# A change to a kernel

A Trainium2 kernel in raw Bass. Each change is traced through the code before it is run; then its result is given, and at the end why.

## The inputs

The reference program's inputs, by name, type and shape:

~~~text
r_dense_x: float32 [2048, 13]
r_cat_idx: int32 [2048, 26]
L0_rec_emb_table: float32 [26, 12500, 128]
L0_rec_Wd1: float32 [13, 512]
L0_rec_bd1: float32 [512]
L0_rec_Wd2: float32 [512, 256]
L0_rec_bd2: float32 [256]
L0_rec_Wdf: float32 [256, 128]
L0_rec_bdf: float32 [128]
L0_rec_Wt1: float32 [479, 1024]
L0_rec_bt1: float32 [1024]
L0_rec_Wt2: float32 [1024, 1024]
L0_rec_bt2: float32 [1024]
L0_rec_Wt3: float32 [1024, 512]
L0_rec_bt3: float32 [512]
L0_rec_Wt4: float32 [512, 256]
L0_rec_bt4: float32 [256]
L0_rec_Wo: float32 [256, 1]
L0_rec_bo: float32 [1]
~~~

## The kernel

This version passes the check below. Lines that stand in the diff are not repeated here, as marked.

~~~python
import numpy as np
import concourse.bass as bass
from concourse import mybir
from contextlib import ExitStack
F32 = mybir.dt.float32
F32R = mybir.dt.float32r
I32 = mybir.dt.int32
U32 = mybir.dt.uint32
ALU = mybir.AluOpType
ACT = mybir.ActivationFunctionType
P = 128
B, CONT, CATS, VOCAB, E = 2048, 13, 26, 12500, 128
FEATS = CATS + 1
PAIRS = FEATS * CATS // 2
CHUNK = 256
PARTS = [(c * CHUNK, CHUNK) for c in range(B // CHUNK)]
WIDE = 512
WIDE_PARTS = [(q * WIDE, WIDE) for q in range(B // WIDE)]
TILES = B // P
S = 4
GROUPS = P // S
UNIT = 16
J = 32
# ... lines 24 to 88 stand in the diff
            "dense": int(kind == "dense")}
COUNTS = [counts(s) for s in STEPS]
SO_FAR = [{k: sum(c[k] for c in COUNTS[:n]) for k in KINDS} for n in range(len(STEPS) + 1)]
TOTAL = SO_FAR[-1]
ACC_STEPS = [n for n, c in enumerate(COUNTS) if c["acc"]]
def t2_plan():
    held, used, slot_of, loads = [None] * T2_SLOTS, [-1] * T2_SLOTS, {}, []
# ... lines 96 to 101 stand in the diff
                loads.append((m, k, used[k]))
            k = held.index(m)
            used[k] = SO_FAR[n]["acc"]
            slot_of[n] = (k, sum(1 for one in loads if one[1] == k))
    return slot_of, loads
T2_SLOT, T2_LOADS = t2_plan()
def splits_by(acc):
    return SO_FAR[ACC_STEPS[acc] + 1]["split"]
def made_at(at, k):
    _, part, layer, _ = STEPS[at]
    for n in range(at - 1, -1, -1):
        s = STEPS[n]
        if s[1] != part:
            continue
        made = None
# ... lines 117 to 134 stand in the diff
        def sb(name, shape, dt=F32):
            return ctx.enter_context(nc.sbuf_tensor(name, shape, dt))
        def sem(name):
# ... lines 138 to 150 stand in the diff
        wt2 = sb("wt2", [P, T2_SLOTS, 2, 1024], F32R)
        eye = sb("eye", [P, P])
        bias = sb("bias", [P, BIASES])
# ... lines 154 to 176 stand in the diff
        low_w = sem("low_w")
        low_y = sem("low_y")
        low_dense = sem("low_dense")
        even_bank_read = sem("even_bank_read")
# ... lines 181 to 204 stand in the diff
            "t1": wt1, "t3": wt3, "t4": wt4,
        }
        t2_bits = wt2[:].rearrange("p k a n -> p k (a n)").bitcast(F32)
        t2_slots = [wt2[:, k].rearrange("p a (k n) -> p a k n", n=128) for k in range(T2_SLOTS)]
# ... lines 209 to 222 stand in the diff
                return P, None, dense[:, columns(step)], first
            if dst == "h4":
                return P, None, h4[:, m, :], first + m
            return P, [blocks_in(step, dst)[:, a, m, :] for a in range(2)], None, first + m
        def dense_made(part):
            n = max(n for n, s in enumerate(STEPS)
                    if s[0] == "strip" and s[2] == "df" and s[1][0] <= part[0])
            return SO_FAR[n + 1]["acc"]
        def bank_copies(kind, n, slot):
            if kind == "flip":
# ... lines 233 to 244 stand in the diff
                return t2_slots[m % T2_SLOTS][:, a]
            n = PIECE[layer][0]
            return weights[layer][:, a, :, m * n:(m + 1) * n]
# ... lines 248 to 292 stand in the diff
                           channel_multiplier=0).then_inc(first_row_set, 1)
            for t in range(TILES):
                if t < 2:
                    pool.wait_ge(cat_step, 4 * (t + 1))
                if t >= SLOTS:
                    pool.wait_ge(tile_flipped, t - SLOTS + 1)
                for c in range(CATS):
                    nc.gpsimd.indirect_dma_start(
                        gathered[:, t % SLOTS, c, :], None, table,
# ... lines 302 to 308 stand in the diff
                given, kept = cat[:, tiles], kept_rows[:, tiles]
                nc.vector.tensor_scalar(kept, given, 0.0, float(VOCAB), ALU.is_lt, ALU.mult).then_inc(cat_step, 1)
                dve.wait_ge(cat_step, 4 * n + 1)
                nc.vector.tensor_tensor(kept, given, kept, ALU.add).then_inc(cat_step, 1)
                dve.wait_ge(cat_step, 4 * n + 2)
# ... lines 314 to 341 stand in the diff
                    nc.vector.tensor_tensor(piece_target(number, 1), piece_raw(number),
                                            piece_target(number, 0).bitcast(F32), ALU.subtract).then_inc(low_w, 1)
                if kind in HALVES:
                    for g, n in enumerate(HALVES[kind][step[-1]]):
                        number = now["bank"] + g
                        if number % 2 == 0:
                            dve.wait_ge(bank_done, number + 1)
                            for to, given in bank_copies(kind, n, number % BANKS):
                                final_copy = nc.vector.tensor_copy(to, given)
                            final_copy.then_inc(even_bank_read, 1)
                if kind == "flip" and step[-1] == 1:
                    dve.wait_ge(bank_done, SO_FAR[at + 1]["bank"])
                    dve.wait_ge(acc_read, dense_made(step[1]))
                    nc.vector.tensor_copy(
                        feats[:, :, :, CATS].rearrange("p g s -> p s g"),
                        dense[:, columns(step)].rearrange("p (s t g) -> p t s g", s=S, g=GROUPS)[:, step[2]]
                    ).then_inc(tile_flipped, 1)
                if kind == "pair" and step[3] == 0:
                    dve.wait_ge(unit_done, now["unit"] + 1)
                    nc.vector.tensor_copy(unit_target(step[2], 0), products[0]).then_inc(even_unit_read, 1)
                if kind == "dense":
                    dve.wait_ge(high_dense, now["dense"] + 1)
                    nc.vector.tensor_tensor(x[:, 1, 3, :], dense[:, columns(step)],
                                            x[:, 0, 3, :].bitcast(F32), ALU.subtract).then_inc(low_dense, 1)
        @block.scalar
# ... lines 367 to 408 stand in the diff
                        number = now["bank"] + g
                        if number % 2 == 1:
                            act.wait_ge(bank_done, number + 1)
                            for to, given in bank_copies(kind, n, number % BANKS):
                                final_copy = nc.scalar.activation(to, given, ACT.Copy)
                            final_copy.then_inc(odd_bank_read, 1)
                if kind == "pair" and step[3] == 1:
                    act.wait_ge(unit_done, now["unit"] + 1)
                    nc.scalar.activation(unit_target(step[2], 1), products[1], ACT.Copy).then_inc(odd_unit_read, 1)
                if kind == "dense":
                    act.wait_ge(acc_read, dense_made(step[1]))
                    nc.scalar.activation(x[:, 0, 3, :], dense[:, columns(step)], ACT.Copy).then_inc(high_dense, 1)
        @block.tensor
        def _(pe):
# ... lines 423 to 462 stand in the diff
                if kind == "out":
# ... lines 464 to 470 stand in the diff
                    if kind == "flip":
                        tile = now["tile"]
                        pe.wait_ge(gather_in[tile % SLOTS], 16 * CATS * (tile // SLOTS + 1))
                    else:
                        pe.wait_ge(even_unit_read, upto(now["unit"], odd=False))
                        pe.wait_ge(odd_unit_read, upto(now["unit"], odd=True))
                    for g, n in enumerate(HALVES[kind][step[-1]]):
                        number = now["bank"] + g
                        if number >= BANKS:
# ... lines 480 to 488 stand in the diff
                    pe.wait_ge(tile_flipped, now["tile"])
                    pe.wait_ge(odd_bank_read, upto(now["bank"], odd=True))
                    if now["unit"] < 2:
                        pe.wait_ge(unit_zeroed, 1)
                    else:
                        pe.wait_ge((even_unit_read, odd_unit_read)[u], now["unit"] // 2)
                    for v in range(UNIT):
                        for s in range(S):
                            one = feats[:, u * UNIT + v, s, :]
                            mm = nc.tensor.matmul(unit[J * s:J * s + FEATS, u, v * CATS:(v + 1) * CATS],
# ... lines 499 to 512 stand in the diff
           L0_rec_bt3, L0_rec_Wt4, L0_rec_bt4, L0_rec_Wo, L0_rec_bo):
    import concourse.bacc as bacc
    from concourse.bass_utils import run_bass_kernel_spmd
    idx = np.asarray(r_cat_idx)
# ... lines 517 to 530 stand in the diff
    }
    given = {k: np.ascontiguousarray(v) for k, v in given.items()}
    nc = bacc.Bacc("TRN2", target_bir_lowering=False, num_devices=1)
    ap = {k: nc.dram_tensor(k, v.shape, mybir.dt.from_np(v.dtype), kind="ExternalInput").ap()
          for k, v in given.items()}
    out = nc.dram_tensor("out", (B, 1), F32, kind="ExternalOutput").ap()
    dlrm(nc, ap["xT"], ap["idx"], ap["table"], ap["ident"], ap["w1"],
         {k: ap["w_" + k] for k in LAYERS}, ap["biases"], ap["wo"], ap["bo"], out)
    r = run_bass_kernel_spmd(nc, [given], core_ids=[0])
    return r.results[0]["out"]
~~~

## The check

Each version is built for the chip and then run in the instruction-level simulator with its race detector on. The run must end, and the outputs must be finite and agree with the reference within bounds. A version can fail by a data race, a semaphore race, a deadlock, NaN or inf, wrong values, a read of memory that it has not written, or a refusal by the build. The simulator fills memory that was never written with NaN and refuses most reads of bytes that still belong to an earlier tile.

## Change 1, to the kernel above

~~~diff
--- before.py
+++ after.py
@@ -24,65 +24,98 @@
 BANKS = 4
 ACCS = 2
 SLOTS = 2
-FIRST_PAIR = [sum(FEATS - 1 - r for r in range(i)) for i in range(CATS)]
-PAIR_BLOCKS = [(r, min(P, PAIRS - r)) for r in range(0, PAIRS, P)]
-X_BLOCKS = PAIR_BLOCKS + [(PAIRS, E)]
+TWOS = CATS // 2
+LONG = 6
+WIDTH = [CATS - 2 * q for q in range(TWOS)]
+START = [sum(WIDTH[:q]) for q in range(TWOS)]
+HEAD, TAIL = START[LONG], sum(WIDTH[LONG:])
+ODD_TAIL = HEAD + 64
+COLUMNS = ODD_TAIL + TAIL
+X_HEIGHTS = [HEAD, HEAD, 64 + TAIL, E]
+def pair_of(block, row):
+    if block == 3:
+        return PAIRS + row
+    odd = block == 1 or (block == 2 and row >= 64)
+    at = row if block < 2 else HEAD + row - 64 * odd
+    if row >= X_HEIGHTS[block] or at >= HEAD + TAIL:
+        return PAIRS + E
+    q = max(q for q in range(TWOS) if START[q] <= at)
+    i, j = 2 * q + odd, 2 * q + 1 + at - START[q]
+    return sum(FEATS - 1 - r for r in range(i)) + j - i - 1 if j > i else PAIRS + E
+X_ROWS = [pair_of(block, row) for block in range(4) for row in range(P)]
 FLIPS = [list(range(c, min(c + 4, CATS))) for c in range(0, CATS, 4)]
-REGROUPS = [list(range(i, min(i + 4, CATS))) for i in range(0, CATS, 4)]
+REGROUPS = [list(range(q, min(q + 4, TWOS))) for q in range(0, TWOS, 4)]
 FULL = lambda n: [(k, P) for k in range(n)]
 LAYERS = {
     "d2": ("h1", "h2", FULL(4), 2, 4),
     "df": ("h2", "dense", FULL(2), 1, 6),
-    "t1": ("x", "h1", [(3, P)] + [(k, n) for k, (_, n) in enumerate(PAIR_BLOCKS)], 8, 7),
+    "t1": ("x", "h1", [(k, X_HEIGHTS[k]) for k in (3, 0, 1, 2)], 8, 7),
     "t2": ("h1", "h2", FULL(8), 8, 15),
     "t3": ("h2", "h1", FULL(8), 4, 23),
     "t4": ("h1", "h4", FULL(4), 2, 27),
 }
 BIASES = 29
-PIECE = {"d2": (256, 1), "df": (128, 1), "t1": (256, 4), "t3": (128, 4), "t4": (256, 1), "t2": (128, 8)}
+PIECE = {"d2": (256, 1), "df": (128, 1), "t1": (256, 4), "t4": (256, 1), "t3": (128, 4), "t2": (128, 8)}
 PIECES = [(layer, m) for layer, (_, n) in PIECE.items() for m in range(n)]
+T3_FIRST, T2_FIRST = PIECES.index(("t3", 0)), PIECES.index(("t2", 0))
 T2_SLOTS = 3
+RAWS = 2
 def strips_of(part, *layers):
     return [("strip", part, layer, m) for layer in layers for m in t2_order(part, layer)]
 def t2_order(part, layer):
     n = LAYERS[layer][3]
     back = layer == "t2" and part[0] // CHUNK % 2
     return reversed(range(n)) if back else range(n)
-def pieces(*which):
+def pieces(which):
     return [("piece", None, layer, m) for layer, m in which]
-def bottom(q):
-    part = WIDE_PARTS[q]
-    return [("spread", part, m) for m in range(4)] + strips_of(part, "d2", "df")
+def piece(layer, *which):
+    return pieces([(layer, m) for m in which or range(PIECE[layer][1])])
+def spreads(q):
+    return [("spread", WIDE_PARTS[q], m) for m in range(4)]
 def features(part, k):
     return [("flip", part, k, 0), ("flip", part, k, 1), ("pair", part, k, 0), ("pair", part, k, 1)]
 def regroups(part):
     return [("regroup", part, 0), ("regroup", part, 1)]
 def stacks(part):
-    return [("dense", part)] + [("stack", part, b) for b in range(len(PAIR_BLOCKS))]
-FEATURES_AT = ((2, 3, 4, 5), (9, 10, 11, 12))
+    return [("dense", part)] + [("stack", part, b) for b in range(2)]
+def woven(strips, *inserted):
+    out = []
+    for n, s in enumerate(strips):
+        for place, steps in inserted:
+            out += steps if place == n else []
+        out.append(s)
+    for place, steps in inserted:
+        out += steps if place >= len(strips) else []
+    return out
+def first_part():
+    part = PARTS[0]
+    steps = piece("d2") + piece("df") + spreads(0) + [("rest", None)]
+    layers = [strips_of(q, "d2", "df") for q in WIDE_PARTS]
+    early = [pieces([one]) for one in PIECES[2:T3_FIRST]]
+    steps += layers[0][0:1] + early[0] + spreads(1) + layers[0][1:2] + early[1]
+    steps += layers[1][0:1] + layers[0][2:3] + spreads(2) + layers[1][1:2] + early[2]
+    steps += layers[2][0:1] + layers[1][2:3] + spreads(3) + layers[2][1:2] + early[3]
+    steps += layers[3][0:1] + layers[2][2:3] + layers[3][1:2] + early[4] + layers[3][2:3]
+    steps += features(part, 0) + piece("t3") + features(part, 1) + regroups(part) + stacks(part)
+    return steps + woven(strips_of(part, "t1"), *[(2 * m + 1, piece("t2", m)) for m in range(T2_SLOTS)])
+NEXT_AT = (2, 3, 4, 5, 8, 9, 10, 11, 12, 13)
+FIRST_NEXT_AT = (1, 2, 4, 5, 11, 12, 13, 14, 14, 14)
 def mixed(part, following):
     strips = strips_of(part, "t2", "t3", "t4")
-    before = {n: [] for n in range(len(strips))}
-    for k, places in enumerate(FEATURES_AT):
-        for n, s in zip(places, features(following, k)):
-            before[n].append(s)
-    out = []
-    for n, s in enumerate(strips):
-        out += before[n] + [s]
-    out += [("regroup", following, 0), ("out", part), ("regroup", following, 1)]
-    return out + stacks(following) + strips_of(following, "t1")
-STEPS = (pieces(*PIECES[0:2]) + bottom(0) + pieces(*PIECES[2:5]) + bottom(1) + pieces(*PIECES[5:8])
-         + bottom(2) + pieces(*PIECES[8:11]) + features(PARTS[0], 0) + bottom(3) + pieces(*PIECES[11:])
-         + features(PARTS[0], 1) + regroups(PARTS[0]) + stacks(PARTS[0]) + strips_of(PARTS[0], "t1"))
+    steps = features(following, 0) + features(following, 1) + regroups(following)
+    out = woven(strips, *[(place, [step]) for place, step in zip(FIRST_NEXT_AT if part == PARTS[0] else NEXT_AT, steps)],
+                *[(m + 1, piece("t2", m + T2_SLOTS)) for m in range(8 - T2_SLOTS) if part == PARTS[0]])
+    return out + stacks(following) + [("out", part)] + strips_of(following, "t1")
+STEPS = first_part()
 for one, following in zip(PARTS, PARTS[1:]):
     STEPS += mixed(one, following)
 STEPS += strips_of(PARTS[-1], "t2", "t3", "t4") + [("out", PARTS[-1])]
-HALVES = {"flip": (range(0, 4), range(4, len(FLIPS))), "regroup": (range(0, 4), range(4, len(REGROUPS)))}
-KINDS = ("acc", "split", "piece", "bank", "unit", "tile", "dense")
+HALVES = {"flip": (range(0, 4), range(4, len(FLIPS))), "regroup": (range(0, 2), range(2, len(REGROUPS)))}
+KINDS = ("spread", "acc", "split", "piece", "bank", "unit", "tile", "dense")
 def counts(step):
     kind = step[0]
     split = kind in ("spread", "stack") or (kind == "strip" and step[2] not in ("df", "t4"))
-    return {"acc": int(kind in ("spread", "strip", "stack", "out")), "split": int(split),
+    return {"spread": int(kind == "spread"), "acc": int(kind in ("strip", "stack", "out")), "split": int(split),
             "piece": int(kind == "piece"),
             "bank": len(HALVES[kind][step[-1]]) if kind in HALVES else 0,
             "unit": int(kind == "pair"), "tile": int(kind == "flip" and step[-1] == 1),
@@ -96,6 +129,8 @@
     for n in ACC_STEPS:
         if STEPS[n][0] == "strip" and STEPS[n][2] == "t2":
             m = STEPS[n][3]
+            if STEPS[n][1] == PARTS[0]:
+                held[m % T2_SLOTS] = m
             if m not in held:
                 k = min(range(T2_SLOTS), key=lambda j: used[j])
                 held[k] = m
@@ -117,18 +152,17 @@
         if s[0] == "spread":
             made = ("h1", s[2])
         elif s[0] == "stack":
-            made = ("x", s[2])
+            made = ("x", k if s[2] == (k == 2) else None)
         elif s[0] == "strip":
             made = (LAYERS[s[2]][1], s[3])
         if made == (LAYERS[layer][0], k):
             return SO_FAR[n + 1]["split"]
 def upto(number, odd):
     return (number + (not odd)) // 2
-def piece_dmas(number):
-    return 3 if PIECES[number][0] == "t1" else 1
+def spread_split(part, m):
+    return SO_FAR[STEPS.index(("spread", part, m)) + 1]["split"]
 def raw_landed(number):
-    return 16 * sum(piece_dmas(n) for n in range(number % 2, number + 1, 2))
-T2_FIRST = PIECES.index(("t2", 0))
+    return 16 * (number // RAWS + 1)
 def dlrm(nc, xT, idx, table, ident, w1, w, biases, wo, bo, out):
     ctx = ExitStack()
     with ctx:
@@ -138,13 +172,14 @@
             return ctx.enter_context(nc.semaphore(name))
         gathered = sb("gathered", [P, SLOTS, CATS, E])
         feats = sb("feats", [P, GROUPS, S, FEATS])
-        prods = sb("prods", [P, CHUNK // S, CATS])
-        rows = sb("rows", [P, S, PAIRS])
+        prods = sb("prods", [P, CATS, CHUNK // S])
+        rows = sb("rows", [P, S, COLUMNS])
         h1 = sb("h1", [P, 2, 8, CHUNK], F32R)
         h2 = sb("h2", [P, 2, 8, CHUNK], F32R)
         h4 = sb("h4", [P, 2, CHUNK])
         dense = sb("dense", [P, B])
-        raw = sb("raw", [P, 2, 1024])
+        x = sb("x", [P, 2, 4, CHUNK], F32R)
+        raw = sb("raw", [P, RAWS, 1024])
         wt1 = sb("wt1", [P, 2, 4, 1024], F32R)
         wt3 = sb("wt3", [P, 2, 8, 512], F32R)
         wt4 = sb("wt4", [P, 2, 4, 256], F32R)
@@ -154,23 +189,23 @@
         wo_s = sb("wo_s", [P, 2])
         bo_s = sb("bo_s", [1, 1])
         row_of = sb("row_of", [P, TILES, CATS], U32)
-        y = sb("y", [1, 2, CHUNK])
+        y = sb("y", [1, CHUNK])
         split_t2 = nc.dram_tensor("split_t2", (8, P, 2048), F32, kind="Internal").ap()
         bank = ctx.enter_context(nc.psum_tensor("bank", [P, BANKS, 512], F32))
         unit = ctx.enter_context(nc.psum_tensor("unit", [P, 2, 512], F32))
-        acc = ctx.enter_context(nc.psum_tensor("acc", [P, ACCS, WIDE], F32))
+        acc = ctx.enter_context(nc.psum_tensor("acc", [P, ACCS, 2, CHUNK], F32))
         wide_in = sem("wide_in")
         constants_in = sem("constants_in")
         cat_in = sem("cat_in")
-        raw_in = [sem("raw_in0"), sem("raw_in1")]
+        raw_in = [sem("raw_in%d" % k) for k in range(RAWS)]
         t2_out = [sem("t2_out%d" % k) for k in range(T2_SLOTS)]
         t2_in = [sem("t2_in%d" % k) for k in range(T2_SLOTS)]
         gather_in = [sem("gather_in0"), sem("gather_in1")]
-        y_out = [sem("y_out0"), sem("y_out1")]
+        y_out = sem("y_out")
         first_row_set = sem("first_row_set")
-        zeroed = sem("zeroed")
+        wide_set = sem("wide_set")
         cat_step = sem("cat_step")
-        raw_zeroed = sem("raw_zeroed")
+        rows_zeroed = sem("rows_zeroed")
         unit_zeroed = sem("unit_zeroed")
         wide_h = sem("wide_h")
         wide_ready = sem("wide_ready")
@@ -181,24 +216,29 @@
         even_unit_read = sem("even_unit_read")
         tile_flipped = sem("tile_flipped")
         high_w = sem("high_w")
+        rest_h = sem("rest_h")
+        spread_high = sem("spread_high")
         acc_read = sem("acc_read")
         high_dense = sem("high_dense")
         odd_bank_read = sem("odd_bank_read")
         odd_unit_read = sem("odd_unit_read")
+        spread_done = sem("spread_done")
         acc_done = sem("acc_done")
         bank_done = sem("bank_done")
         unit_done = sem("unit_done")
-        x = h2[:, :, 0:4, :]
         regions = {"x": x, "h1": h1, "h2": h2}
         wide_regions = {n: regions[n][:].rearrange("p a (k o) w -> p a k (o w)", o=WIDE // CHUNK) for n in ("h1", "h2")}
         feats_flat = feats[:].rearrange("p g s j -> p (g s j)")
         wide_x_raw, wide_w_raw = feats_flat[:, 0:B], feats_flat[:, B:B + 512]
-        products = [unit[:, u, 0:UNIT * CATS].rearrange("p (g i) -> p g i", i=CATS) for u in range(2)]
-        kept_rows = prods[:, 0:TILES, :]
-        early = rows[:].rearrange("p s n -> p (s n)").bitcast(I32)
+        products = [unit[:, u, 0:UNIT * CATS].rearrange("p (g i) -> p i g", i=CATS) for u in range(2)]
+        kept_rows = prods[:].rearrange("p i g -> p (i g)")[:, 0:TILES * CATS].rearrange("p (t c) -> p t c", c=CATS)
+        rows_flat = rows[:].rearrange("p s n -> p (s n)")
+        early = rows_flat.bitcast(I32)
         cat, first_row = [early[:, k * TILES * CATS:(k + 1) * TILES * CATS].rearrange("p (t c) -> p t c", c=CATS)
                           for k in range(2)]
         wide_x, wide_w = wt2[:, 2].rearrange("p a n -> p (a n)"), wt2[:, 1, 1, 0:512]
+        odd_spread = wt3[:].rearrange("p a k n -> p (a k n)")[:, 0:2 * 4 * WIDE].rearrange(
+            "p (a k w) -> p a k w", a=2, w=WIDE)
         weights = {
             "d2": wt2[:, 0].rearrange("p a (k n) -> p a k n", n=256),
             "df": wt2[:, 1, 0, 0:512].rearrange("p (a k n) -> p a k n", a=2, n=128),
@@ -209,14 +249,20 @@
         block = ctx.enter_context(nc.Block())
         def columns(step):
             return slice(step[1][0], step[1][0] + step[1][1])
+        def result_at(step, number):
+            if step[0] == "spread":
+                return bank[:, step[2], :]
+            return acc[:, number % ACCS].rearrange("p h w -> p (h w)")[:, 0:step[1][1]]
         def blocks_in(step, region):
-            return (wide_regions if step[1][1] == WIDE else regions)[region]
+            if step[1][1] == WIDE:
+                odd = step[1][0] // WIDE % 2
+                if region == "h1":
+                    return odd_spread if odd else wide_regions["h1"]
+                return wide_regions["h2"][:, :, 2 * odd:2 * odd + 2, :]
+            return regions[region]
         def acc_target(step):
             if step[0] == "spread":
-                return P, [wide_regions["h1"][:, a, step[2], :] for a in range(2)], None, step[2]
-            if step[0] == "stack":
-                n = PAIR_BLOCKS[step[2]][1]
-                return n, [x[0:n, a, step[2], :] for a in range(2)], None, None
+                return P, [blocks_in(step, "h1")[:, a, step[2], :] for a in range(2)], None, None
             _, dst, _, _, first = LAYERS[step[2]]
             m = step[3]
             if dst == "dense":
@@ -233,12 +279,23 @@
                 c, m = FLIPS[n][0], len(FLIPS[n])
                 return [(feats[:, :, :, c:c + m].rearrange("p g s c -> p c s g"),
                          bank[:, slot, 0:m * P].rearrange("p (c s g) -> p c s g", c=m, s=S))]
-            groups = CHUNK // S
-            return [(rows[0:groups, :, FIRST_PAIR[i]:FIRST_PAIR[i] + CATS - i],
-                     bank[0:groups, slot, q * P:(q + 1) * P].rearrange("p (s j) -> p s j", s=S)[:, :, i + 1:FEATS])
-                    for q, i in enumerate(REGROUPS[n])]
+            out = []
+            for c, q in enumerate(REGROUPS[n]):
+                given = bank[:, slot, c * P:(c + 1) * P].rearrange("p (s j) -> p s j", s=S)[:, :, 2 * q + 1:FEATS]
+                if q < LONG:
+                    out.append((rows[:, :, START[q]:START[q] + WIDTH[q]], given))
+                else:
+                    for half, at in ((slice(0, 64), START[q]), (slice(64, P), START[q] + ODD_TAIL - HEAD)):
+                        out.append((rows[half, :, at:at + WIDTH[q]], given[half]))
+            return out
+        def stacked(step, number):
+            both = acc[:, number % ACCS]
+            if step[2] == 0:
+                return [(slice(0, HEAD), slice(0, 2), both[0:HEAD])]
+            return [(slice(0, 64), slice(2, 3), both[0:64, 0:1, :]),
+                    (slice(64, 64 + TAIL), slice(2, 3), both[64:64 + TAIL, 1:2, :])]
         def unit_target(k, u):
-            return prods[:, k * GROUPS + u * UNIT:k * GROUPS + (u + 1) * UNIT, :]
+            return prods[:, :, k * GROUPS + u * UNIT:k * GROUPS + (u + 1) * UNIT]
         def piece_target(number, a):
             layer, m = PIECES[number]
             if layer == "t2":
@@ -248,45 +305,37 @@
         def piece_raw(number):
             layer = PIECES[number][0]
             n, k = PIECE[layer][0], len(LAYERS[layer][2])
-            return raw[:, number % 2, 0:k * n].rearrange("p (k n) -> p k n", n=n)
+            return raw[:, number % RAWS, 0:k * n].rearrange("p (k n) -> p k n", n=n)
         @block.sync
         def _(sp):
             sp.dma_start(cat[:], idx).then_inc(cat_in, 16)
-            sp.wait_ge(zeroed, 1)
+            def load(number):
+                layer, m = PIECES[number]
+                slot, to, n = number % RAWS, piece_raw(number), PIECE[layer][0]
+                cols = slice(m * n, (m + 1) * n)
+                sp.dma_start(to, w[layer][:, cols].rearrange("(k p) n -> p k n", p=P)).then_inc(raw_in[slot], 16)
+            def keep_t2(m):
+                sp.wait_ge(low_w, T2_FIRST + m + 1)
+                sp.dma_start(split_t2[m], t2_bits[:, m % T2_SLOTS]).then_inc(t2_out[m % T2_SLOTS], 16)
+            for number in range(RAWS):
+                load(number)
+            sp.wait_ge(wide_set, 2)
             for q in range(4):
-                sp.dma_start(wide_w_raw[32 * q:32 * q + CONT], w1).then_inc(wide_in, 16)
                 sp.dma_start(wide_x_raw[32 * q:32 * q + CONT], xT).then_inc(wide_in, 16)
-            sp.wait_ge(raw_zeroed, 2)
-            for number, (layer, m) in enumerate(PIECES):
-                slot, to = number % 2, piece_raw(number)
-                n = PIECE[layer][0]
-                cols = slice(m * n, (m + 1) * n)
-                if number >= 2:
-                    sp.wait_ge(low_w, number - 1)
-                if layer == "t1":
-                    a, c = PAIR_BLOCKS[2]
-                    sp.dma_start(to[:, 0:2], w[layer][0:a, cols].rearrange("(k p) n -> p k n", p=P)
-                                 ).then_inc(raw_in[slot], 16)
-                    sp.dma_start(to[0:c, 2], w[layer][a:a + c, cols]).then_inc(raw_in[slot], 16)
-                    sp.dma_start(to[:, 3], w[layer][PAIRS:PAIRS + E, cols]).then_inc(raw_in[slot], 16)
-                else:
-                    sp.dma_start(to, w[layer][:, cols].rearrange("(k p) n -> p k n", p=P)).then_inc(raw_in[slot], 16)
-                if number > T2_FIRST:
-                    k = number - 1 - T2_FIRST
-                    sp.wait_ge(low_w, number)
-                    sp.dma_start(split_t2[k], t2_bits[:, k % T2_SLOTS]
-                                 ).then_inc(t2_out[k % T2_SLOTS], 16)
-            k = 7
-            sp.wait_ge(low_w, len(PIECES))
-            sp.dma_start(split_t2[k], t2_bits[:, k % T2_SLOTS]).then_inc(t2_out[k % T2_SLOTS], 16)
+            for number in range(RAWS, len(PIECES)):
+                sp.wait_ge(low_w, number - RAWS + 1)
+                load(number)
+                if number - RAWS >= T2_FIRST:
+                    keep_t2(number - RAWS - T2_FIRST)
+            for m in range(8 - RAWS, 8):
+                keep_t2(m)
             for k in range(T2_SLOTS):
                 sp.wait_ge(t2_out[k], 16 * len(range(k, 8, T2_SLOTS)))
             for m, k, used in T2_LOADS:
                 if used >= 0:
                     sp.wait_ge(acc_done, used + 1)
                 sp.dma_start(t2_bits[:, k], split_t2[m]).then_inc(t2_in[k], 16)
-            for k in range(2):
-                sp.wait_ge(y_out[k], 16 * len(PARTS) // 2)
+            sp.wait_ge(y_out, 16 * len(PARTS))
         @block.gpsimd
         def _(pool):
             nc.gpsimd.iota(first_row[:], pattern=[[0, TILES], [VOCAB, CATS]], base=0,
@@ -302,7 +351,9 @@
                         bass.IndirectOffsetOnAxis(row_of[:, t, c:c + 1], 0)).then_inc(gather_in[t % SLOTS], 16)
         @block.vector
         def _(dve):
-            nc.vector.memset(feats_flat[:, 0:B + 512], 0.0).then_inc(zeroed, 1)
+            nc.vector.memset(wide_w_raw, 0.0).then_inc(wide_set, 1)
+            nc.vector.memset(wide_x_raw, 1.0).then_inc(wide_set, 1)
+            nc.vector.memset(unit[:], 0.0).then_inc(unit_zeroed, 1)
             dve.wait_ge(cat_in, 16)
             dve.wait_ge(first_row_set, 1)
             for n, tiles in enumerate((slice(0, 1), slice(1, TILES))):
@@ -314,28 +365,43 @@
                 nc.vector.tensor_scalar(kept, kept, 0.0, float(VOCAB - 1), ALU.max, ALU.min).then_inc(cat_step, 1)
                 dve.wait_ge(cat_step, 4 * n + 3)
                 nc.vector.tensor_tensor(row_of[:, tiles], kept, first_row[:, tiles], ALU.add).then_inc(cat_step, 1)
-            for k in range(2):
-                nc.vector.memset(raw[:, k], 0.0).then_inc(raw_zeroed, 1)
+            dve.wait_ge(cat_step, 4 * 2)
+            nc.vector.memset(rows_flat, 0.0).then_inc(rows_zeroed, 1)
             dve.wait_ge(wide_in, 16 * 8)
             nc.vector.tensor_copy(wide_w[:], wide_w_raw).then_inc(wide_h, 1)
             nc.vector.tensor_copy(wide_x[:, 0:WIDE], wide_x_raw[:, 0:WIDE]).then_inc(wide_h, 1)
-            nc.vector.tensor_copy(wide_x[:, WIDE:B], wide_x_raw[:, WIDE:B]).then_inc(wide_h, 1)
             dve.wait_ge(wide_h, 1)
             for q in (32, 96):
                 nc.vector.tensor_tensor(wide_w[q:q + 32], wide_w_raw[q:q + 32], wide_w[q:q + 32].bitcast(F32),
                                         ALU.subtract)
-            for n, cols in enumerate((slice(0, WIDE), slice(WIDE, B))):
-                dve.wait_ge(wide_h, n + 2)
-                nc.vector.tensor_tensor(wide_x[64:128, cols], wide_x_raw[64:128, cols],
-                                        wide_x[64:128, cols].bitcast(F32), ALU.subtract).then_inc(wide_ready, 1)
-            nc.vector.memset(unit[:], 0.0).then_inc(unit_zeroed, 1)
+            dve.wait_ge(wide_h, 2)
+            nc.vector.tensor_tensor(wide_x[64:128, 0:WIDE], wide_x_raw[64:128, 0:WIDE],
+                                    wide_x[64:128, 0:WIDE].bitcast(F32), ALU.subtract).then_inc(wide_ready, 1)
             for at, step in enumerate(STEPS):
                 kind, now = step[0], SO_FAR[at]
-                if COUNTS[at]["split"]:
+                if kind == "stack":
+                    dve.wait_ge(acc_read, now["acc"] + 1)
+                    for height, k, given in stacked(step, now["acc"]):
+                        final_low = nc.vector.tensor_tensor(x[height, 1, k, :], given,
+                                                            x[height, 0, k, :].bitcast(F32), ALU.subtract)
+                    final_low.then_inc(low_y, 1)
+                elif COUNTS[at]["split"]:
                     height, parts, _, _ = acc_target(step)
-                    dve.wait_ge(acc_read, now["acc"] + 1)
-                    given = acc[0:height, now["acc"] % ACCS, 0:step[1][1]]
-                    nc.vector.tensor_tensor(parts[1], given, parts[0].bitcast(F32), ALU.subtract).then_inc(low_y, 1)
+                    if kind == "spread":
+                        dve.wait_ge(spread_high, now["spread"] + 1)
+                    else:
+                        dve.wait_ge(acc_read, now["acc"] + 1)
+                    given = result_at(step, now["acc"])[0:height]
+                    if kind == "spread":
+                        nc.vector.scalar_tensor_tensor(parts[1], given, 0.0, parts[0].bitcast(F32),
+                                                       ALU.max, ALU.subtract).then_inc(low_y, 1)
+                    else:
+                        nc.vector.tensor_tensor(parts[1], given, parts[0].bitcast(F32), ALU.subtract
+                                                ).then_inc(low_y, 1)
+                if kind == "rest":
+                    dve.wait_ge(rest_h, 1)
+                    nc.vector.tensor_tensor(wide_x[64:128, WIDE:B], wide_x_raw[64:128, WIDE:B],
+                                            wide_x[64:128, WIDE:B].bitcast(F32), ALU.subtract).then_inc(wide_ready, 1)
                 if kind == "piece":
                     number = now["piece"]
                     dve.wait_ge(high_w, number + 1)
@@ -367,42 +433,54 @@
         def _(act):
             for to, given in ((bias, biases), (eye, ident), (wo_s, wo), (bo_s, bo)):
                 act.dma_start(to[:], given).then_inc(constants_in, 16)
+            act.wait_ge(wide_set, 1)
+            for q in range(4):
+                act.dma_start(wide_w_raw[32 * q:32 * q + CONT + 1], w1).then_inc(wide_in, 16)
             act.wait_ge(constants_in, 16 * 4)
-            nc.scalar.activation(y[0:1, 0, 0:1], bo_s[0:1, 0:1], ACT.Sigmoid)
+            nc.scalar.activation(y[0:1, 0:1], bo_s[0:1, 0:1], ACT.Sigmoid)
             for at, step in enumerate(STEPS):
                 kind, now = step[0], SO_FAR[at]
                 number = now["acc"]
+                if kind == "spread":
+                    _, halves, _, _ = acc_target(step)
+                    act.wait_ge(spread_done, now["spread"] + 1)
+                    nc.scalar.activation(halves[0], result_at(step, None), ACT.Relu).then_inc(spread_high, 1)
                 if COUNTS[at]["acc"]:
                     act.wait_ge(acc_done, number + 1)
-                if kind in ("spread", "strip", "stack"):
+                if kind == "stack":
+                    for height, k, given in stacked(step, number):
+                        final_high = nc.scalar.activation(x[height, 0, k, :], given, ACT.Copy)
+                    final_high.then_inc(acc_read, 1)
+                if kind == "strip":
                     height, parts, plain, column = acc_target(step)
-                    slot, width = number % ACCS, step[1][1]
-                    source = acc[0:height, slot, 0:width]
-                    func, b = (ACT.Copy, 0.0) if column is None else (ACT.Relu, bias[:, column:column + 1])
+                    source = result_at(step, number)[0:height]
+                    b = bias[:, column:column + 1]
                     if parts is None:
-                        nc.scalar.activation(plain, source, func, bias=b).then_inc(acc_read, 1)
-                    elif kind == "stack":
-                        nc.scalar.activation(parts[0], source, func, bias=b).then_inc(acc_read, 1)
+                        nc.scalar.activation(plain, source, ACT.Relu, bias=b).then_inc(acc_read, 1)
                     else:
-                        nc.scalar.activation(parts[0], source, func, bias=b)
-                        nc.scalar.activation(source, source, func, bias=b).then_inc(acc_read, 1)
+                        nc.scalar.activation(parts[0], source, ACT.Relu, bias=b)
+                        nc.scalar.activation(source, source, ACT.Relu, bias=b).then_inc(acc_read, 1)
                 if kind == "out":
                     part = step[1][0] // CHUNK
-                    if part >= 2:
-                        act.wait_ge(y_out[part % 2], 16 * (part // 2))
-                    nc.scalar.activation(y[0:1, part % 2, :], acc[0:1, number % ACCS, 0:CHUNK],
+                    if part:
+                        act.wait_ge(y_out, 16 * part)
+                    nc.scalar.activation(y[0:1, :], result_at(step, number)[0:1],
                                          ACT.Sigmoid, bias=bo_s[0:1, 0:1]).then_inc(acc_read, 1)
                     act.wait_ge(acc_read, number + 1)
-                    act.dma_start(out[columns(step)].rearrange("b o -> o b"), y[0:1, part % 2, :]
-                                  ).then_inc(y_out[part % 2], 16)
+                    act.dma_start(out[columns(step)].rearrange("b o -> o b"), y[0:1, :]
+                                  ).then_inc(y_out, 16)
+                if kind == "rest":
+                    act.wait_ge(wide_in, 16 * 8)
+                    nc.scalar.activation(wide_x[:, WIDE:B], wide_x_raw[:, WIDE:B], ACT.Copy).then_inc(rest_h, 1)
                 if kind == "piece":
                     number = now["piece"]
-                    if number == T2_FIRST:
+                    if number == T3_FIRST:
                         act.wait_ge(acc_done, SO_FAR[at]["acc"])
                     if number >= T2_FIRST + T2_SLOTS:
                         k = number - T2_FIRST
+                        act.wait_ge(acc_done, SO_FAR[STEPS.index(("strip", PARTS[0], "t2", k - T2_SLOTS)) + 1]["acc"])
                         act.wait_ge(t2_out[k % T2_SLOTS], 16 * (k // T2_SLOTS))
-                    act.wait_ge(raw_in[number % 2], raw_landed(number))
+                    act.wait_ge(raw_in[number % RAWS], raw_landed(number))
                     nc.scalar.activation(piece_target(number, 0), piece_raw(number), ACT.Copy).then_inc(high_w, 1)
                 if kind in HALVES:
                     for g, n in enumerate(HALVES[kind][step[-1]]):
@@ -423,40 +501,46 @@
             pe.wait_ge(constants_in, 16 * 4)
             for at, step in enumerate(STEPS):
                 kind, now = step[0], SO_FAR[at]
-                if kind == "piece":
+                if kind in ("piece", "rest"):
                     continue
-                slot, width = now["acc"] % ACCS, step[1][1]
-                if COUNTS[at]["acc"] and now["acc"] >= ACCS:
-                    before = now["acc"] - ACCS
-                    pe.wait_ge(acc_read, before + 1)
-                    if COUNTS[ACC_STEPS[before]]["split"]:
-                        pe.wait_ge(low_y, splits_by(before))
+                if COUNTS[at]["acc"]:
+                    result = result_at(step, now["acc"])
+                    if now["acc"] >= ACCS:
+                        before = now["acc"] - ACCS
+                        if COUNTS[ACC_STEPS[before]]["split"]:
+                            pe.wait_ge(low_y, splits_by(before))
+                        else:
+                            pe.wait_ge(acc_read, before + 1)
                 if kind == "spread":
                     m = step[2]
                     pe.wait_ge(wide_ready, 1 if step[1][0] == 0 else 2)
-                    nc.tensor.matmul(acc[:, slot, 0:width], wide_w[:, m * P:(m + 1) * P], wide_x[:, columns(step)],
-                                     start=True, stop=True).then_inc(acc_done, 1)
+                    if step[1][0]:
+                        pe.wait_ge(low_y, spread_split(WIDE_PARTS[step[1][0] // WIDE - 1], m))
+                    nc.tensor.matmul(result_at(step, None), wide_w[:, m * P:(m + 1) * P], wide_x[:, columns(step)],
+                                     start=True, stop=True).then_inc(spread_done, 1)
                 if kind == "strip":
                     src, _, blocks, strips, _ = LAYERS[step[2]]
                     layer, m = step[2], step[3]
                     given = blocks_in(step, src)
                     if layer == "t2":
                         k, loads = T2_SLOT[at]
-                        pe.wait_ge(t2_in[k], 16 * loads)
+                        if loads:
+                            pe.wait_ge(t2_in[k], 16 * loads)
                         strip = t2_slots[k]
                     else:
-                        n = PIECE[layer][0]
+                        strip = weights[layer][:, :, :, m * P:(m + 1) * P]
+                    n = PIECE[layer][0]
+                    if step[1][0] == 0 and m * P % n == 0:
                         pe.wait_ge(low_w, PIECES.index((layer, m * P // n)) + 1)
-                        strip = weights[layer][:, :, :, m * P:(m + 1) * P]
                     opening = STEPS[at - 1][0] != "strip" or STEPS[at - 1][2] != layer
                     for n, (k, height) in enumerate(blocks):
-                        if src == "x" and k == 3:
+                        if opening and src == "x" and k == 3:
                             pe.wait_ge(low_dense, now["dense"])
                         elif opening:
                             pe.wait_ge(low_y, made_at(at, k))
                         for a, b in ((0, 0), (0, 1), (1, 0)):
                             mm = nc.tensor.matmul(
-                                acc[:, slot, 0:width], strip[0:height, a, k, :], given[0:height, b, k, :],
+                                result, strip[0:height, a, k, :], given[0:height, b, k, :],
                                 start=(n == 0 and (a, b) == (0, 0)),
                                 stop=(n == len(blocks) - 1 and (a, b) == (1, 0)))
                     mm.then_inc(acc_done, 1)
@@ -464,7 +548,7 @@
                     h4_at = max(n for n in range(at) if STEPS[n][0] == "strip" and STEPS[n][2] == "t4")
                     pe.wait_ge(acc_read, SO_FAR[h4_at + 1]["acc"])
                     for k in range(2):
-                        mm = nc.tensor.matmul(acc[0:1, slot, 0:width], wo_s[:, k:k + 1], h4[:, k, :],
+                        mm = nc.tensor.matmul(result[0:1], wo_s[:, k:k + 1], h4[:, k, :],
                                               start=(k == 0), stop=(k == 1))
                     mm.then_inc(acc_done, 1)
                 if kind in HALVES:
@@ -480,9 +564,11 @@
                             odd = number % 2
                             pe.wait_ge((even_bank_read, odd_bank_read)[odd], upto(number - BANKS + 1, odd))
                         for q, one in enumerate((FLIPS, REGROUPS)[kind == "regroup"][n]):
-                            source = gathered[:, now["tile"] % SLOTS, one, :] if kind == "flip" else prods[:, :, one]
-                            height = P if kind == "flip" else CHUNK // S
-                            mm = nc.tensor.transpose(bank[0:height, number % BANKS, q * P:(q + 1) * P], source, eye[:])
+                            if kind == "flip":
+                                source = gathered[:, now["tile"] % SLOTS, one, :]
+                            else:
+                                source = prods[:, 2 * one:2 * one + 2, :].rearrange("p i g -> p (i g)")
+                            mm = nc.tensor.transpose(bank[:, number % BANKS, q * P:(q + 1) * P], source, eye[:])
                         mm.then_inc(bank_done, 1)
                 if kind == "pair":
                     u = step[3]
@@ -499,14 +585,16 @@
                                                   one, one[:, 0:CATS], start=True, stop=True)
                     mm.then_inc(unit_done, 1)
                 if kind == "stack":
-                    first, n = PAIR_BLOCKS[step[2]]
                     if step[2] == 0:
+                        pe.wait_ge(rows_zeroed, 1)
                         pe.wait_ge(even_bank_read, upto(now["bank"], odd=False))
                         pe.wait_ge(odd_bank_read, upto(now["bank"], odd=True))
                     groups = CHUNK // S
+                    cols = (slice(0, HEAD), slice(HEAD, COLUMNS))[step[2]]
+                    height = cols.stop - cols.start
                     for s in range(S):
-                        mm = nc.tensor.transpose(acc[0:n, slot, s * groups:(s + 1) * groups],
-                                                 rows[0:groups, s, first:first + n], eye[0:groups, 0:groups])
+                        mm = nc.tensor.transpose(acc[0:height, now["acc"] % ACCS, :, s * groups:(s + 1) * groups],
+                                                 rows[:, s, cols], eye[:])
                     mm.then_inc(acc_done, 1)
 def kernel(r_dense_x, r_cat_idx, L0_rec_emb_table, L0_rec_Wd1, L0_rec_bd1, L0_rec_Wd2, L0_rec_bd2,
            L0_rec_Wdf, L0_rec_bdf, L0_rec_Wt1, L0_rec_bt1, L0_rec_Wt2, L0_rec_bt2, L0_rec_Wt3,
@@ -517,14 +605,15 @@
     idx = np.concatenate([idx[a:a + n].reshape(S, n // P, GROUPS, CATS).transpose(0, 2, 1, 3) for a, n in PARTS], axis=2)
     biases = np.concatenate([np.asarray(b).reshape(-1, P) for b in (
         L0_rec_bd1, L0_rec_bd2, L0_rec_bdf, L0_rec_bt1, L0_rec_bt2, L0_rec_bt3, L0_rec_bt4)])
+    t1 = np.asarray(L0_rec_Wt1)
     given = {
         "xT": np.asarray(r_dense_x).T,
         "idx": idx.reshape(P, TILES, CATS),
         "table": np.asarray(L0_rec_emb_table).reshape(CATS * VOCAB, E),
         "ident": np.eye(P, dtype=np.float32),
-        "w1": L0_rec_Wd1,
+        "w1": np.concatenate([np.asarray(L0_rec_Wd1), np.asarray(L0_rec_bd1)[None]]),
         "w_d2": L0_rec_Wd2, "w_df": L0_rec_Wdf,
-        "w_t1": L0_rec_Wt1, "w_t2": L0_rec_Wt2, "w_t3": L0_rec_Wt3, "w_t4": L0_rec_Wt4,
+        "w_t1": np.concatenate([t1, np.zeros_like(t1[0:1])])[X_ROWS], "w_t2": L0_rec_Wt2, "w_t3": L0_rec_Wt3, "w_t4": L0_rec_Wt4,
         "biases": biases.T,
         "wo": np.asarray(L0_rec_Wo).reshape(2, P).T,
         "bo": np.asarray(L0_rec_bo).reshape(1, 1),
~~~

### Trace

1. The diff in order.
   - Constants: TWOS, HEAD, TAIL, X_ROWS; `t4` before `t3` in PIECE.
   - Steps: `first_part`, `woven`, `mixed`, a `rest` step, and `spread` counted apart from `acc`.
   - t2_plan: slots pinned for the first part. `made_at` maps stacks to x blocks.
   - Buffers: `prods` transposed, `rows` [P,4,246], separate `x`, `y` single, `acc` viewed [2,2,256], spreads moved to `bank`, odd spreads in `wt3`.
   - SP: `load`/`keep_t2`, no raw memset. DVE: ones memset, rows memset, fused max/subtract.
   - ACT: w1 DMAs, spread and stack copies. PE: new waits, paired regroup transposes, two stacks.
   - Host: w1 gains the bias row, w_t1 is permuted with zero rows.

2. Space is close to the limit. Bytes per partition: gathered 26624, feats 13824, prods 6656, rows 3936, h1 16384, h2 16384, h4 2048, dense 8192, x 8192, raw 8192, wt1 32768, wt3 32768, wt4 8192, wt2 24576, eye 512, bias 116, wo and bo 12, row_of 1664, y 1024. The sum is 212064, about 212128 with small tiles rounded to 32. The Trainium skill's SBUF page gives about 208 KiB usable, 212992. It fits by under 1 KiB. PSUM stays 4+2+2 banks.

3. Pair layout. WIDTH is 26,24,...,2. HEAD = 26+24+22+20+18+16 = 126, TAIL = 56, ODD_TAIL = 190, COLUMNS = 246. Heights are 126, 126, 120, 128. Regroup q=0 transposes `prods[:, 0:2, :]` as 128 columns, so bank partition is 64*(i odd)+g and column is 32s+j. The copy takes j from 1 to 26 into columns 0..25. For q=6 the even half goes to column 126 and the odd half to 190. Stack 0 transposes 126 columns into [126,2,64] pieces, half 0 even and half 1 odd. Stack 1 takes columns 126..245: rows 0..55 even tail, 64..119 odd tail. `pair_of(2, 64)` gives at=126, q=6, i=13, j=13, which maps to the zero row, as a diagonal should. `pair_of(2, 65)` gives j=14. Last: row 119, at=181, q=12, i=25, j=26. Right.

4. Are unwritten cells read? Rows 56..63 of block 2 come from columns 182..189, which no copy writes, and each half of the tail leaves the other half's columns alone. `nc.vector.memset(rows_flat, 0.0)` fills all 984 words after `cat_step` 8, so cat and first_row (832 words) are finished with. PE waits `rows_zeroed`. The regroup writers on ACT and DVE come behind `bank_done`, whose PE stream first waited for `wide_ready`, incremented by DVE after the memset. The unused partitions 27..31 of each unit group are zeroed by the unit memset. Closed.

5. Wide inputs. `wide_w_raw` is memset to 0, `wide_x_raw` to 1.0. w1 goes in after `wide_set` 1, xT after 2; eight DMAs give 128. Row 13 of each group has x=1 and w=bias; the rest is 1*0. The low half of 1.0 is 0. So Relu without bias is right: the high is `ACT.Relu`, the low is max(given,0) minus high. The fused instruction has one PSUM and one SBUF input, which is legal.

6. Does `rest` deadlock? ACT: pieces 0 and 1, four spreads, rest. PE spreads(0) needs `wide_ready` 1, made before the DVE loop. DVE `rest` waits `rest_h`, and ACT gives it before strip d2 0. PE spreads(1) waits `wide_ready` 2. No cycle. Raw loads 0 and 1 are issued before any SP wait.

7. Spread banks. spreads(1) m waits `low_y` of spread 0's m; DVE read after `spread_high`, so both readers are past. Could flips 0..3, which skip the `number >= BANKS` wait, hit unread spreads(3)? `layers[3][0:1]` follows a piece, so it is opening and waits `made_at` for all four blocks. Flips come later on PE. Closed.

8. h1 and wt3 reuse. spreads(2) writes h1 after both d2 strips of part 0; spreads(3) writes odd_spread after `layers[1][1:2]`. Matmuls complete in order per the Trainium skill's TensorE page, so `spread_done` implies those reads. h2 uses separate halves for even and odd parts, and `layers[2][0:1]` follows `layers[0][2:3]`. At piece 7 (T3_FIRST) ACT waits all acc so far, which includes every d2 and df; this also frees wide_x, wide_w and d2 in wt2 for t2 pieces 11..13.

9. Openings. df of part 0 follows d2 of part 1, a different layer, hence opening. `layers[3][1:2]` follows a df. In t1 the woven pieces merely repeat waits. For x, k=0,1 match stack 0 and k=2 matches stack 1; each stack raises `low_y` once, matching its split count. k=3 waits low_dense.

10. Weights. Piece order in STEPS is 0..18. SP: number 2 waits low_w 1; number 13 waits 12, loads slot 1, then `keep_t2(0)`; number 18 waits 17, keeps 5; 6 and 7 follow. Raw 13 expects 16*7, and slot 1 has seven loads. Each slot has one load in flight, so no count is borrowed.
   - ACT piece t2 3 sits at place 1, after strip 0; it waits that strip and t2_out[0] 16. Piece t2 6 sits at place 4, after strip 3, waiting 32, given by keep_t2(3) after low_w 15. Strip 3 waits low_w 15. No cycle.
   - After part 0 the slots hold 6,7,5; T2 loads begin after all t2_out totals 48,48,32.

11. Acc waits. For a split predecessor PE waits only low_y, but DVE's low follows acc_read, so ACT is covered too. The acc parity no longer includes spreads and all engines use the same count. Stack reads use [126,2,256] against `x[...,0:2,:]`, and [64,1,256] or [56,1,256] at partitions 0 and 64. Shapes agree.

12. Late reuse. `x` is rewritten at dense after ACT has waited for t2..t4 strips, so the t1 reads are past. rows are rewritten behind `bank_done` of later regroups, after earlier stacks. The `y` rewrite waits `16 * part` of its own DMAs. `out` after the stacks still finds h4 intact, since the next t4 is far later. FIRST_NEXT_AT entries at 14 are appended after the 14 strips in order pair 1, regroup 0, regroup 1.

13. Operand form. The stack transpose has a split output [126,2,64] against 128 identity columns: equal counts, one bank. Four fp32 transposes in a bank cover disjoint columns and accumulate nothing. Whether the builder wants equal ranks is not printed.

14. Forecast: no fault follows from the lines. The riskiest new access is flips writing `bank` after spreads, closed by `pe.wait_ge(low_y, made_at(at, k))`. Residual risk lies in the sub-kilobyte margin and the split transpose output. A pass is expected.

Verdict before the run: it passes the check (chance of passing: 80 in 100).

### Result

The version passed the check.

## Why change 1 passed

A near version failed with a data race:

~~~text
PsumBankConflict: PSUM bank conflict (core 0): Activation READ(acc) and the earlier PE WRITE(acc) both use PSUM bank 6, partitions 0-31, and nothing orders them: the earlier instruction is PE instruction #489 and engine Activation is only synchronized with PE instructions through #477.
Prior Instruction I-3830 :  PE Matmult out=[dt.float32@acc_set+256:[[1024, 128], [1, 256]]] in=[dt.float32r@x_set+512:[[2048, 120], [1, 256]], dt.float32r@wt1_set+6272:[[8192, 120], [1, 128]]] start_tensor_calc=False stop_tensor_calc=True tile_size=(128, 128) tile_position=(0, 0)  update:S[acc_done]++1
[cut]
~~~

From that version to this one (the hunks that bear on the fault; 2 others are left out):

~~~diff
--- before.py
+++ after.py
@@ -23,5 +23,5 @@
 J = 32
 BANKS = 4
-HALVES_OF_ACC = 4
+ACCS = 2
 SLOTS = 2
 TWOS = CATS // 2
@@ -125,18 +125,4 @@
 TOTAL = SO_FAR[-1]
 ACC_STEPS = [n for n, c in enumerate(COUNTS) if c["acc"]]
-def acc_width(step):
-    return 2 if step[0] == "stack" else step[1][1] // CHUNK
-def acc_plan():
-    stood, place, plan = [None] * HALVES_OF_ACC, 0, []
-    for number, n in enumerate(ACC_STEPS):
-        width = acc_width(STEPS[n])
-        place += -place % width
-        taken = [(place + k) % HALVES_OF_ACC for k in range(width)]
-        plan.append((taken[0], sorted({stood[k] for k in taken} - {None})))
-        for k in taken:
-            stood[k] = number
-        place += width
-    return plan
-ACC_PLAN = acc_plan()
 def t2_plan():
     held, used, slot_of, loads = [None] * T2_SLOTS, [-1] * T2_SLOTS, {}, []
@@ -208,5 +194,5 @@
         bank = ctx.enter_context(nc.psum_tensor("bank", [P, BANKS, 512], F32))
         unit = ctx.enter_context(nc.psum_tensor("unit", [P, 2, 512], F32))
-        acc = ctx.enter_context(nc.psum_tensor("acc", [P, HALVES_OF_ACC, CHUNK], F32))
+        acc = ctx.enter_context(nc.psum_tensor("acc", [P, ACCS, 2, CHUNK], F32))
         wide_in = sem("wide_in")
         constants_in = sem("constants_in")
@@ -267,6 +253,5 @@
             if step[0] == "spread":
                 return bank[:, step[2], :]
-            first, width = ACC_PLAN[number][0], acc_width(step)
-            return acc[:, first:first + width, :].rearrange("p b w -> p (b w)")
+            return acc[:, number % ACCS].rearrange("p h w -> p (h w)")[:, 0:step[1][1]]
         def blocks_in(step, region):
             if step[1][1] == WIDE:
@@ -521,5 +506,6 @@
                 if COUNTS[at]["acc"]:
                     result = result_at(step, now["acc"])
-                    for before in ACC_PLAN[now["acc"]][1]:
+                    if now["acc"] >= ACCS:
+                        before = now["acc"] - ACCS
                         if COUNTS[ACC_STEPS[before]]["split"]:
                             pe.wait_ge(low_y, splits_by(before))
~~~

The place most easily broken is `acc`. `bank` and `unit` take 4 and 2 PSUM banks. `acc` as `[P, ACCS, 2, CHUNK]` gives each `number % ACCS` 2 × 256 × 4 = 2048 bytes, one whole bank, and a 256-column strip leaves the other half of it idle. Before PE reuses a bank it waits for the readers of `now["acc"] - ACCS`: `low_y` for a split result, which DVE raises only after `acc_read`, otherwise `acc_read`. PE therefore fills one bank while ACT and DVE read the other.

The near version placed results by halves. `acc_plan` recorded only who last stood in the same half, so two consecutive 256-column strips could share a bank with no wait between them.

The message fits this. Its writer starts at `acc_set+256`, the second half. `wt1_set+6272` is 4096 + 2 × 1024 + 128: a = 1, k = 2, m = 1, the last matmul of the second t1 strip. A t1 strip has 4 × 3 = 12 matmuls, and 489 − 477 = 12, so ACT had waited only for the strip before. The reader is likely that earlier strip's Relu.

The deciding rule is in the message and in the Trainium skill's PSUM page: two engines must be kept apart by bank and quadrant, not by address. Disjoint columns do not help.

The trace in hindsight. The forecast was right. Step 11 decided it: `low_y` follows `acc_read`, so one wait covers both readers. It counted parity but never said that each number owns a whole bank, so ACT's read cannot meet the next strip's write; step 2 gives only the bank totals. Step 14 ranked flips after spreads as the riskiest access, while the near version's run shows the `acc` placement to be a place where a close variant breaks.

Recounted: 212064 bytes against about 208 KiB, heights 126, 126, 120, 128, raw wait 16*7, `t2_out` 48, 48, 32.

Step 13's doubt about operand ranks rested on unprinted builder behaviour. The pass settles it for the build and simulator, as it does the space doubt; chip behaviour was not run.

To carry over. When a change alters how PSUM results are placed, map each result to its physical bank and check that PE's wait covers every ACT and DVE reader of that bank, including readers of other columns in the same quadrants.
